# A change to a kernel

A Trainium2 kernel in raw Bass. Each change is traced through the code before it is run; then its result is given, and at the end why.

## The kernel

This version passes the check below. Parts that the changes do not touch are left out, as marked.

~~~python
from contextlib import ExitStack
import numpy as np
import concourse.bass as bass
from concourse import mybir
F32 = mybir.dt.float32
F32R = mybir.dt.float32r
I32 = mybir.dt.int32
U32 = mybir.dt.uint32
ALU = mybir.AluOpType
ACT = mybir.ActivationFunctionType
AX = mybir.AxisListType
P = 128
D = 128
NB, T = 16, 512
NC = T // P
H, HD, NS = 8, 64, 64
NQ = H // 2
DI = H * HD
DZ = 2 * D
NK = DZ // P
E, TOPK = 12, 3
HID = 512
NH = HID // P
NG = E * D // T
EG = E // NG
NR = 3
B2ROW = 32
DTROW = 64
LOROW = 32
LN_EPS = 1e-5
MIX_USES = (
    [("xT", "xT", 1), ("dtB", "dt_raw", 1), ("BC", "BC", 1)]
    + [(f"z{k}", "silu", k + 1) for k in range(NK)]
    + [(f"X{c}", "Xd", c + 1) for c in range(NC)]
    + [(f"zg{q}", "zg", q + 1) for q in range(NQ)]
    + [("G", "Gm", 1), ("cum", "cumexp", 1), ("ends", "ends", 1)]
    + [(f"st{c}", "state", c + 1) for c in range(NC - 1)]
    + [("seg0", "segexp", 1)]
    + [u for q in range(NQ) for u in (
        (f"decb{q}", "decb", q + 1), (f"inter{q}", "inter", q + 1), (f"XT{q}", "skip", q + 1),
        (f"seg{2 * q + 1}", "segexp", 2 * q + 2), (f"seg{2 * q + 2}", "segexp", 2 * q + 3), (f"intra{q}", "y", q + 1))
       if u[0] != f"seg{2 * NQ}"]
    + [("out", "v", 1)]
)
MIX_USE = {u[0]: n for n, u in enumerate(MIX_USES)}
NX = 3
class Batch:
    def __init__(self, reg, off):
        self.reg, self.off = reg, off
    def prev(self):
        return Batch(self.reg, self.off - 1)
    def index(self):
        if self.reg is None:
            return self.off
        return self.reg + self.off if self.off else self.reg
class Product:
    def __init__(self, sem, name, n, step=1):
        self.sem, self.name, self.n, self.step = sem, name, n, step
        self.done = 0
def layer_program(nc, x, Wz, Win, Wzg, Wout, dt_bias, A_log, D_param, P_w, U1T, U2T, U3T, W1T, W2T, b2, out):
    ctx = ExitStack()
    with ctx:
        def sb(name, shape, dt=F32):
            return ctx.enter_context(nc.sbuf_tensor(name, shape, dt))
        w1_hi, w1_lo = sb("w1_hi", [P, E, HID], F32R), sb("w1_lo", [P, E, HID], F32R)
        w2_hi, w2_lo = sb("w2_hi", [P, NH, E * D], F32R), sb("w2_lo", [P, NH, E * D], F32R)
        wbc_hi, wbc_lo = sb("wbc_hi", [P, 2 * NS], F32R), sb("wbc_lo", [P, 2 * NS], F32R)
        wz_hi, wz_lo = sb("wz_hi", [P, DZ], F32R), sb("wz_lo", [P, DZ], F32R)
        wx_hi, wx_lo = sb("wx_hi", [P, DI], F32R), sb("wx_lo", [P, DI], F32R)
        wzg_hi, wzg_lo = sb("wzg_hi", [P, NK, DI], F32R), sb("wzg_lo", [P, NK, DI], F32R)
        wbdt = sb("wbdt", [P, P])
        wout = sb("wout", [P, NQ, D])
        router = sb("router", [P, P])
        b2_sb = sb("b2_sb", [NS, D])
        ident, upper = sb("ident", [P, P]), sb("upper", [P, P])
        strict_r = sb("strict_r", [P, P], F32R)
        pick_f, pick = sb("pick_f", [P, E]), sb("pick", [P, E], F32R)
        pairs = sb("pairs", [P, DI], F32R)
        iota_i, iota_e = sb("iota_i", [P, E], I32), sb("iota_e", [P, E])
        bias_b, neg_a, d_col = sb("bias_b", [P, H]), sb("neg_a", [P, H]), sb("d_col", [P, NQ])
        x_in = sb("x_in", [P, NC, D])
        xT = sb("xT", [P, T])
        xT_hi, xT_lo = sb("xT_hi", [P, T], F32R), sb("xT_lo", [P, T], F32R)
        BT, CT = sb("BT", [NS, T]), sb("CT", [NS, T])
        B_tok = sb("B_tok", [P, NC, NS])
        Xd = sb("Xd", [P, NC, DI])
        Ua_hi, Ua_lo = sb("Ua_hi", [P, T], F32R), sb("Ua_lo", [P, T], F32R)
        Gm = sb("Gm", [P, NC, P])
        Wt = sb("Wt", [P, 2, 2 * T])
        S = sb("S", [NS, NC - 1, DI])
        pw, ut = S[:, 0, 0:D], S[:, 0, D:2 * D]
        decb = sb("decb", [P, T])
        yt = sb("yt", [P, T])
        zg = sb("zg", [P, NQ, T])
        dt_s = sb("dt_s", [P, 6, NC * H])
        delta, a = sb("delta", [P, NC, H]), sb("a", [P, NC, H])
        a_hi, a_lo = sb("a_hi", [P, NC, H], F32R), sb("a_lo", [P, NC, H], F32R)
        ends = sb("ends", [P, (NC - 1) * H])
        total = sb("total", [NS, NC * H])
        silu = Wt[:, 0, :].rearrange("p (k t) -> p k t", k=NK)
        pairs_f = Wt[:, 1, 0:DI]
        strict = Wt[:, 0, 0:P]
        Xde = Wt[:, :, :].rearrange("p a b -> p (a b)")[:, 0:(NC - 1) * DI].rearrange("p (c n) -> p c n", c=NC - 1)
        rows = sb("rows", [P, T])
        rows_s = sb("rows_s", [P, T], F32R)
        fbuf = sb("fbuf", [P, 4, T])
        x1 = fbuf[:, 0, :].rearrange("p (c d) -> p c d", c=NC)
        x1T = fbuf[:, 1, :]
        acc = sb("acc", [P, NC, D])
        acc_odd = sb("acc_odd", [P, D])
        wide = [fbuf[:, 2, :], fbuf[:, 3, :]]
        sp_hi, sp_lo = sb("sp_hi", [P, NH, T], F32R), sb("sp_lo", [P, NH, T], F32R)
        lg = fbuf[:, 3, 0:NC * NR * E].rearrange("p (g e) -> p g e", e=E)
        mx = fbuf[:, 3, NC * NR * E:NC * NR * (E + 8)].rearrange("p (g e) -> p g e", e=8)
        ix = sb("ix", [P, NC * NR, 8], U32)
        hot = fbuf[:, 2, 0:TOPK * NC * NR * E].rearrange("p (k g e) -> p k g e", k=TOPK, g=NC * NR)
        ssum, srec = sb("ssum", [P, NC * NR]), sb("srec", [P, NC * NR])
        dw2_new, dw2 = sb("dw2_new", [P, NC, E]), sb("dw2", [P, NC, E])
        dwpad = sb("dwpad", [P, NC, DTROW])
        st6, mv, nrm = sb("st6", [P, NC, 6]), sb("mv", [P, NC, 2]), sb("nrm", [P, 6, NC])
        xb = [ctx.enter_context(nc.psum_tensor(f"mix_bank{n}", [P, T], F32)) for n in range(NX)]
        hb = [ctx.enter_context(nc.psum_tensor(f"exp_bank{n}", [P, T], F32)) for n in range(NH)]
        rb = ctx.enter_context(nc.psum_tensor("row_bank", [P, T], F32))
        prods = {}
        def product(name, n, step=1):
            prods[name] = Product(ctx.enter_context(nc.semaphore(name)), name, n, step)
        for name, n in dict(
            ps_xT=1, xT=1, xT_lo=1, ps_dtB=1, dt_raw=1, dt_v=15, dt_s=2, dt_q=1, a_split=1, ps_BC=1, BC=1,
            ps_z=NK, tanh=NK, silu=NK, silu_hi=NK, silu_lo=NK, ps_X=NC, Xd=NC, ps_zg=NQ, zg=NQ,
            ps_G=1, Gm=1, ps_cum=1, cumexp=1, cum_hi=1, cum_lo=1, ps_ends=1, ends=1, Xde=NC - 1,
            ps_st=NC - 1, state=NC - 1, st_tmp=NC - 2, ps_decb=NQ, decb=NQ, Ua=2 * NQ, Ua_lo=2 * NQ, ps_seg=2 * NQ, segexp=2 * NQ,
            W=2 * NQ, ps_inter=NQ, inter=NQ, ps_XT=NQ, skip=NQ, ps_intra=NQ, y=NQ, gated=NQ, ps_out=1, v=1,
            ln1_v=7, ln1_s=2, x1=1, ps_x1T=1, x1T=1, ps_lg=1, lg=1, rt_v=8, rt_s=1, dw=1, ps_dwT=1, dwT=1, dw_hi=1,
            dw_lo=1, ps_row=E, xw=E, xw_hi=E, xw_lo=E, ps_h=E - 1, ps_h_full=NH, gelu=NH, gelu_hi=NH, gelu_lo=NH // 2, gelu_lo_v=NH // 2, ps_b2=1, acc=1,
            ps_y=NC * NG, comb=NC * (E + 1), ln2_v=7, ln2_s=2, o=1,
        ).items():
            product(name, n)
        product("x_in", 1, 16)
        product("stored", 1, 16)
        sems = {n: ctx.enter_context(nc.semaphore("set_" + n)) for n in
                ("mix_w", "win", "wbdt", "small", "decay_par", "ring0", "ring1", "ring2", "ring3", "w_hi", "w_lo0", "w_lo1", "masks", "cast", "chain", "alog", "ps_r", "router", "pad")}
        waited = {}
        def wait(eng, name, b, k=None):
            p = prods[name]
            v = b.off * p.n * p.step + (p.n if k is None else k) * p.step
            seen = waited.setdefault(id(eng), {})
            if (b.reg is None and v <= 0) or seen.get(name, -10**9) >= v:
                return
            seen[name] = v
            eng.wait_ge(p.sem, v if b.reg is None else b.reg * (p.n * p.step) + v)
        def alone(eng):
            eng.nop(nofuse=True)
        def sig(name, ins):
            p = prods[name]
            p.done += 1
            ins.then_inc(p.sem, p.step)
        def link(eng, name, b, ins, count):
            count[0] += 1
            sig(name, ins)
            wait(eng, name, b, count[0])
        def mm3(ps, pairs, start=True, stop=True, before=lambda j: None):
            last = None
            n = len(pairs)
            for j, (s_hi, s_lo, m_hi, m_lo) in enumerate(pairs):
                before(j)
                nc.tensor.matmul(ps, s_hi, m_hi, start=start and j == 0, stop=False)
                nc.tensor.matmul(ps, s_hi, m_lo, start=False, stop=False)
                last = nc.tensor.matmul(ps, s_lo, m_hi, start=False, stop=stop and j == n - 1)
            return last
        def mix_bank(b, use):
            n = MIX_USE[use]
            if n >= NX:
                before, owner = n - NX, b
            else:
                before, owner = max(m for m in range(len(MIX_USES)) if m % NX == n), b.prev()
            _, reader, k = MIX_USES[before]
            wait(nc.tensor, reader, owner, k)
            return xb[n % NX]
        def bank_of(use):
            return xb[MIX_USE[use] % NX]
        tok = lambda c: slice(c * P, (c + 1) * P)
        PE, DVE, AC, PO, SP = nc.tensor, nc.vector, nc.scalar, nc.gpsimd, nc.sync
        NW = 2 * E
        RING = 4
# ... lines 185 to 187 left out
        def w_tile(k):
            if k < E:
                return W1T[:, k, :], w1_hi[:, k, :], w1_lo[:, k, :]
            kc, g = divmod(k - E, NG)
            cols = slice(g * T, (g + 1) * T)
            return W2T[kc * P:(kc + 1) * P, cols], w2_hi[:, kc, cols], w2_lo[:, kc, cols]
        def setup(eng):
            if eng is SP:
# ... lines 196 to 201 left out
                for k in range(NW):
                    if k == RING:
                        for j in range(2):
                            SP.dma_start(d_col[j * HD:(j + 1) * HD, :],
                                         D_param.rearrange("(q j) -> j q", j=2)[j, :].partition_broadcast(HD),
                                         allow_slow_non_contiguous=True).then_inc(sems["small"], 16)
                        SP.dma_start(wout[:, :, :], Wout.rearrange("(q p) n -> p q n", p=P)).then_inc(sems["small"], 16)
                        SP.dma_start(pw, P_w[:, :]).then_inc(sems["small"], 16)
                        SP.wait_ge(sems["pad"], 2)
                        for r, u in enumerate((U1T, U2T, U3T)):
                            SP.dma_start(ut[:, r * E:(r + 1) * E], u[:, :]).then_inc(sems["small"], 16)
                        SP.dma_start(b2_sb[B2ROW:B2ROW + E, :], b2[:, :]).then_inc(sems["small"], 16)
                    if k >= RING:
# ... lines 215 to 218 left out
            if eng is PO:
                PO.memset(wbdt[:, :], 0.0).then_inc(sems["pad"], 1)
                PO.memset(ut, 0.0).then_inc(sems["pad"], 1)
                for m, v in ((ident[:, :], 0.0), (upper[:, :], 1.0), (strict, 1.0)):
                    PO.memset(m, v).then_inc(sems["masks"], 1)
                PO.memset(pick_f[:, :], 0.0).then_inc(sems["masks"], 1)
                PO.memset(pairs_f, 0.0).then_inc(sems["masks"], 1)
                PO.memset(dwpad[:, :, :], 0.0).then_inc(sems["masks"], 1)
                PO.memset(decb[:, 0:P], 0.0).then_inc(sems["masks"], 1)
                PO.iota(iota_i[:, :], pattern=[[1, E]], base=0, channel_multiplier=0).then_inc(sems["masks"], 1)
                PO.wait_ge(sems["masks"], 8)
# ... lines 230 to 237 left out
                PO.affine_select(out=pairs_f, in_=pairs_f, compare_op=ALU.not_equal, fill=1.0, base=-DTROW,
                                 pattern=[[-1, H], [0, HD]], channel_multiplier=1).then_inc(sems["masks"], 1)
                PO.wait_ge(sems["masks"], 13)
                PO.affine_select(out=pick_f[:, :], in_=pick_f[:, :], compare_op=ALU.not_equal, fill=1.0, base=-LOROW,
                                 pattern=[[-1, E]], channel_multiplier=1).then_inc(sems["masks"], 1)
                PO.affine_select(out=pairs_f, in_=pairs_f, compare_op=ALU.not_equal, fill=1.0, base=-DTROW - LOROW,
                                 pattern=[[-1, H], [0, HD]], channel_multiplier=1).then_inc(sems["masks"], 1)
                PO.wait_ge(sems["decay_par"], 32)
                PO.wait_ge(sems["chain"], 4)
            if eng is DVE:
                DVE.wait_ge(sems["win"], 16)
                DVE.wait_ge(sems["pad"], 1)
                DVE.tensor_copy(wbdt[:, 0:NS], st_win[:, 0:NS]).then_inc(sems["wbdt"], 1)
                DVE.tensor_copy(wbdt[:, NS:NS + H], st_win[:, 2 * NS:2 * NS + H]).then_inc(sems["wbdt"], 1)
                win_parts = ((st_win[:, 0:2 * NS], wbc_hi[:, :], wbc_lo[:, :]), (st_win[:, 2 * NS + H:], wx_hi[:, :], wx_lo[:, :]))
                z_parts = ((st_wz, wz_hi[:, :], wz_lo[:, :]), (st_wzg, wzg_hi[:, :, :], wzg_lo[:, :, :]))
                for n, parts in enumerate((win_parts, z_parts)):
                    if n == 1:
                        DVE.wait_ge(sems["mix_w"], 32)
                        DVE.tensor_scalar(st_wzg, st_wzg, 0.5, None, ALU.mult).then_inc(sems["chain"], 1)
                        DVE.wait_ge(sems["chain"], 2)
                    for src, hi, _ in parts:
# ... lines 260 to 266 left out
                DVE.tensor_copy(pick[:, :], pick_f[:, :]).then_inc(sems["cast"], 1)
                DVE.tensor_copy(pairs[:, :], pairs_f).then_inc(sems["cast"], 1)
                DVE.tensor_copy(iota_e[:, :], iota_i[:, :]).then_inc(sems["cast"], 1)
                for c in range(NC):
                    DVE.tensor_copy(rows_s[:, tok(c)], decb[:, 0:P]).then_inc(sems["cast"], 1)
                DVE.wait_ge(sems["cast"], 8 + NC)
            if eng is PE:
                PE.wait_ge(sems["masks"], 15)
        def neg_a_ready(eng):
            if eng is AC:
                AC.wait_ge(sems["decay_par"], 32)
                AC.activation(neg_a[:, :], neg_a[:, :], ACT.Exp).then_inc(sems["alog"], 1)
            if eng is DVE:
                DVE.wait_ge(sems["alog"], 1)
                DVE.tensor_scalar(neg_a[:, :], neg_a[:, :], -1.0, None, ALU.mult).then_inc(sems["chain"], 1)
        def router_product(eng):
            if eng is PE:
                PE.wait_ge(sems["small"], 16 * 8)
                PE.wait_ge(sems["pad"], 2)
                PE.matmul(rb[:, 0:P], pw, ut, start=True, stop=True).then_inc(sems["ps_r"], 1)
            if eng is DVE:
                DVE.wait_ge(sems["ps_r"], 1)
                DVE.tensor_copy(router[:, :], rb[:, 0:P]).then_inc(sems["router"], 1)
        def split_expert_weights(eng, ks):
            for k in ks:
                _, hi, lo = w_tile(k)
                if eng is AC:
                    AC.wait_ge(sems[f"ring{k % RING}"], 16 * (k // RING + 1))
                    AC.copy(hi, fbuf[:, k % RING, :]).then_inc(sems["w_hi"], 1)
                if eng is (PO, DVE)[k % 2]:
                    eng.wait_ge(sems["w_hi"], k + 1)
                    eng.tensor_tensor(lo, fbuf[:, k % RING, :], hi.bitcast(F32), ALU.subtract).then_inc(sems[f"w_lo{k % 2}"], 1)
        def expert_weights_ready(eng):
            if eng in (PE, DVE, AC):
                eng.wait_ge(sems["w_lo0"], NW // 2)
                eng.wait_ge(sems["w_lo1"], NW // 2)
                eng.wait_ge(sems["w_hi"], NW)
            if eng is PE:
                eng.wait_ge(sems["router"], 1)
# ... lines 306 to 321 left out
        def mix_dt(eng, b):
# ... lines 323 to 331 left out
            if eng is AC:
                wait(AC, "ps_dtB", b)
                wait(AC, "ps_st", b.prev())
                AC.copy(B_tok[:, :, :], ps[:, :, 0:NS])
                wait(AC, "Xd", b.prev())
                sig("dt_raw", AC.copy(delta[:, :, :], ps[:, :, NS:NS + H]))
                wait(AC, "dt_v", b, 4)
                sig("dt_s", AC.activation(e, e, ACT.Exp))
                wait(AC, "dt_v", b, 5)
                sig("dt_s", AC.activation(m, u, ACT.Ln))
# ... lines 342 to 344 left out
            if eng is PO:
                n = [0]
                def step(ins):
                    link(PO, "dt_v", b, ins, n)
                    alone(PO)
                wait(PO, "dt_raw", b)
                step(PO.tensor_tensor(delta[:, :, :], delta[:, :, :], bias_b[:, :].unsqueeze(1).to_broadcast([P, NC, H]),
                                      ALU.add))
                step(PO.tensor_scalar(e, flat, 0.0, None, ALU.min))
                step(PO.tensor_scalar(flat, flat, 0.0, None, ALU.max))
                step(PO.tensor_tensor(e, e, flat, ALU.subtract))
                wait(PO, "dt_s", b, 1)
                alone(PO)
                step(PO.tensor_scalar(u, e, 1.0, None, ALU.add))
                step(PO.tensor_scalar(den, u, -1.0, None, ALU.add))
                step(PO.tensor_scalar(one, den, 0.0, None, ALU.is_equal))
                step(PO.tensor_tensor(den, den, one, ALU.add))
                wait(PO, "dt_q", b)
                step(PO.tensor_tensor(q, q, e, ALU.mult))
                wait(PO, "dt_s", b, 2)
                step(PO.tensor_tensor(q, q, m, ALU.mult))
                step(PO.tensor_tensor(one, one, e, ALU.mult))
                step(PO.tensor_tensor(q, q, one, ALU.add))
                step(PO.tensor_tensor(flat, flat, q, ALU.add))
                wait(PO, "ps_ends", b.prev())
                wait(PO, "Ua", b.prev())
                wait(PO, "Ua_lo", b.prev())
                step(PO.tensor_tensor(a[:, :, :], delta[:, :, :], neg_a[:, :].unsqueeze(1).to_broadcast([P, NC, H]), ALU.mult))
                step(PO.tensor_copy(a_hi[:, :, :], a[:, :, :]))
                sig("a_split", PO.tensor_tensor(a_lo[:, :, :], a[:, :, :], a_hi[:, :, :].bitcast(F32), ALU.subtract))
        def mix_bc(eng, b):
            if eng is PE:
                wait(PE, "xT_lo", b)
                ps = mix_bank(b, "BC")
                sig("ps_BC", mm3(ps[:, :], [(wbc_hi[:, :], wbc_lo[:, :], xT_hi[:, :], xT_lo[:, :])]))
            if eng is AC:
                wait(AC, "ps_BC", b)
                wait(AC, "ps_G", b.prev())
                wait(AC, "ps_inter", b.prev())
                AC.copy(BT[:, :], bank_of("BC")[0:NS, :])
                sig("BC", AC.copy(CT[:, :], bank_of("BC")[NS:2 * NS, :]))
        def mix_load_next(eng, b):
            if eng is SP:
                wait(SP, "ps_xT", b)
                wait(SP, "x1", b)
                sig("x_in", SP.dma_start(x_in[:, :, :], x_rows(Batch(b.reg, b.off + 1))))
        def x_rows(b):
            return x[b.index()].rearrange("(c p) d -> p c d", p=P) if b.reg is None else \
                x[bass.ds(b.index(), 1), :, :].rearrange("o (c p) d -> p (o c) d", p=P)
        def out_rows(b):
            return out[b.index()].rearrange("(c p) d -> p c d", p=P) if b.reg is None else \
                out[bass.ds(b.index(), 1), :, :].rearrange("o (c p) d -> p (o c) d", p=P)
        def mix_z(eng, b):
            for k in range(NK):
                if eng is PE:
                    wait(PE, "xT_lo", b)
                    ps = mix_bank(b, f"z{k}")
                    w = slice(k * P, (k + 1) * P)
                    sig("ps_z", mm3(ps[:, :], [(wz_hi[:, w], wz_lo[:, w], xT_hi[:, :], xT_lo[:, :])]))
                if eng is AC:
                    wait(AC, "ps_z", b, k + 1)
                    wait(AC, "ps_intra", b.prev())
                    sig("tanh", AC.activation(silu[:, k, :], bank_of(f"z{k}")[:, :], ACT.Tanh, scale=0.5))
                if eng is DVE:
                    wait(DVE, "tanh", b, k + 1)
                    sig("silu", DVE.scalar_tensor_tensor(silu[:, k, :], silu[:, k, :], 1.0, bank_of(f"z{k}")[:, :],
                                                         ALU.add, ALU.mult))
        def mix_silu_split(eng, b):
            for k in range(NK):
                if eng is AC:
                    wait(AC, "silu", b, k + 1)
                    wait(AC, "ps_y", b.prev().prev())
                    sig("silu_hi", AC.copy(sp_hi[:, k, :], silu[:, k, :]))
                if eng is PO:
                    wait(PO, "silu_hi", b, k + 1)
                    sig("silu_lo", PO.tensor_tensor(sp_lo[:, k, :], silu[:, k, :], sp_hi[:, k, :].bitcast(F32),
                                                    ALU.subtract))
        def mix_X(eng, b, cs):
            for c in cs:
                if eng is PE:
                    ps = mix_bank(b, f"X{c}")
                    sig("ps_X", mm3(ps[:, :], [(xT_hi[:, tok(c)], xT_lo[:, tok(c)], wx_hi[:, :], wx_lo[:, :])]))
                if eng is DVE:
                    wait(DVE, "ps_X", b, c + 1)
                    wait(DVE, "ps_intra", b.prev())
                    wait(DVE, "a_split", b)
                    sig("Xd", DVE.tensor_tensor(
                        Xd[:, c, :].rearrange("p (h n) -> p h n", h=H),
                        bank_of(f"X{c}")[:, :].rearrange("p (h n) -> p h n", h=H),
                        delta[:, c, :].unsqueeze(2).to_broadcast([P, H, HD]), ALU.mult))
        def mix_zg(eng, b):
            for q in range(NQ):
                if eng is PE:
                    wait(PE, "silu_lo", b)
                    ps = mix_bank(b, f"zg{q}")
                    w = slice(q * P, (q + 1) * P)
                    sig("ps_zg", mm3(ps[:, :], [(wzg_hi[:, k, w], wzg_lo[:, k, w], sp_hi[:, k, :], sp_lo[:, k, :])
                                                for k in range(NK)]))
                if eng is AC:
                    wait(AC, "ps_zg", b, q + 1)
                    wait(AC, "ps_out", b.prev())
                    sig("zg", AC.copy(zg[:, q, :], bank_of(f"zg{q}")[:, :]))
        def mix_scores(eng, b):
            if eng is PE:
                wait(PE, "BC", b)
                ps = mix_bank(b, "G")
                for c in range(NC):
                    last = PE.matmul(ps[:, tok(c)], BT[:, tok(c)], CT[:, tok(c)], start=True, stop=True)
                sig("ps_G", last)
                wait(PE, "a_split", b)
                ps = mix_bank(b, "cum")
                for c in range(1, NC):
                    last = PE.matmul(ps[DTROW:DTROW + H, tok(c - 1)], a[:, c, :], upper[:, :], start=True, stop=True)
                sig("ps_cum", last)
                ps = mix_bank(b, "ends")
                for part, first in ((a_hi, True), (a_lo, False)):
                    PE.matmul(ps[:, 0:(NC - 1) * H], strict_r[:, :], part[:, 0:NC - 1, :].rearrange("p c h -> p (c h)"),
                              start=first, stop=not first)
                sig("ps_ends", PE.matmul(ps[0:NS, 64:64 + NC * H], upper[:, P - 1:P].to_broadcast([P, NS]), a[:, :, :].rearrange("p c h -> p (c h)"),
                                         start=True, stop=True))
            R = slice(DTROW, DTROW + H)
            cols = (NC - 1) * P
            if eng is DVE:
                wait(DVE, "ps_G", b)
                wait(DVE, "W", b.prev())
                sig("Gm", DVE.tensor_tensor(Gm[:, :, :], bank_of("G")[:, :].rearrange("p (c t) -> p c t", c=NC),
                                            upper[:, :].unsqueeze(1).to_broadcast([P, NC, P]), ALU.mult))
                wait(DVE, "cumexp", b)
                wait(DVE, "ps_decb", b.prev())
                sig("cum_hi", DVE.tensor_copy(rows_s[R, 0:cols], rows[R, 0:cols]))
                wait(DVE, "cum_hi", b)
                sig("cum_lo", DVE.tensor_tensor(rows_s[DTROW + LOROW:DTROW + LOROW + H, 0:cols], rows[R, 0:cols],
                                                rows_s[R, 0:cols].bitcast(F32), ALU.subtract))
            if eng is AC:
                wait(AC, "ps_cum", b)
                wait(AC, "cum_lo", b.prev())
                sig("cumexp", AC.activation(rows[R, 0:cols], bank_of("cum")[R, 0:cols], ACT.Exp))
                wait(AC, "ps_ends", b)
                wait(AC, "Xde", b.prev())
                wait(AC, "state", b.prev())
                AC.activation(ends[:, :], bank_of("ends")[:, 0:(NC - 1) * H], ACT.Exp)
                sig("ends", AC.activation(total[:, :], bank_of("ends")[0:NS, 64:64 + NC * H], ACT.Exp))
            if eng is PO:
                for c in range(NC - 1):
                    wait(PO, "ends", b)
                    wait(PO, "Xd", b, c + 1)
                    wait(PO, "silu_lo", b)
                    sig("Xde", PO.tensor_tensor(
                        Xde[:, c, :].rearrange("p (h n) -> p h n", h=H), Xd[:, c, :].rearrange("p (h n) -> p h n", h=H),
                        ends[:, c * H:(c + 1) * H].unsqueeze(2).to_broadcast([P, H, HD]), ALU.mult))
        def mix_states(eng, b):
            for c in range(NC - 1):
                if eng is PE:
                    wait(PE, "Xde", b, c + 1)
                    ps = mix_bank(b, f"st{c}")
                    sig("ps_st", PE.matmul(ps[0:NS, :], B_tok[:, c, :], Xde[:, c, :], start=True, stop=True))
                if eng is DVE:
                    wait(DVE, "ps_st", b, c + 1)
                    wait(DVE, "ps_inter", b.prev())
                    if c == 0:
                        sig("state", DVE.tensor_copy(S[:, 0, :], bank_of("st0")[0:NS, :]))
                    else:
                        wait(DVE, "state", b, c)
                        sig("st_tmp", DVE.tensor_tensor(
                            S[:, c, :].rearrange("p (h n) -> p h n", h=H),
                            S[:, c - 1, :].rearrange("p (h n) -> p h n", h=H),
                            total[:, c * H:(c + 1) * H].unsqueeze(2).to_broadcast([NS, H, HD]), ALU.mult))
                        wait(DVE, "st_tmp", b, c)
                        sig("state", DVE.tensor_tensor(S[:, c, :], S[:, c, :], bank_of(f"st{c}")[0:NS, :], ALU.add))
        def mix_mask(eng, b, u, both=PO):
            HF = NC // 2
            q, f = divmod(u, 2)
            shape = [P, HF, 2, P]
            for on, name, dst, src in ((PO, "Ua", Ua_hi, a_hi), (both, "Ua_lo", Ua_lo, a_lo)):
                if eng is on:
                    wait(on, "a_split", b)
                    wait(on, "ps_seg", b if u else b.prev(), u if u else None)
                    sig(name, on.tensor_tensor(dst[:, :].rearrange("p (c j t) -> p c j t", c=HF, j=2),
                                               upper[:, :].unsqueeze(1).unsqueeze(1).to_broadcast(shape),
                                               src[:, f * HF:(f + 1) * HF, 2 * q:2 * q + 2].bitcast(F32).unsqueeze(3)
                                               .to_broadcast(shape), ALU.mult))
        def mix_decay(eng, b, u, lo_on=PO):
            q, f = divmod(u, 2)
            HF = NC // 2
            cs = slice(f * HF, (f + 1) * HF)
            half = slice(f * T, (f + 1) * T)
            if eng is PE:
                wait(PE, "Ua", b, u + 1)
                wait(PE, "Ua_lo", b, u + 1)
                ps = mix_bank(b, f"seg{u}")
                PE.matmul(ps[:, :], strict_r[:, :], Ua_hi[:, :], start=True, stop=False)
                sig("ps_seg", PE.matmul(ps[:, :], strict_r[:, :], Ua_lo[:, :], start=False, stop=True))
            if u + 1 < 2 * NQ:
                mix_mask(eng, b, u + 1, lo_on)
            if eng is AC:
                wait(AC, "ps_seg", b, u + 1)
                wait(AC, "ps_st", b)
                if q >= 2:
                    wait(AC, "ps_intra", b, q - 1)
                sig("segexp", AC.activation(Wt[:, q % 2, half], bank_of(f"seg{u}")[:, :], ACT.Exp))
            if eng is DVE:
                wait(DVE, "segexp", b, u + 1)
                wv = Wt[:, q % 2, half].rearrange("p (c j t) -> p c j t", c=HF, j=2)
                sig("W", DVE.tensor_tensor(wv, wv, Gm[:, cs, :].unsqueeze(2).to_broadcast([P, HF, 2, P]), ALU.mult))
        def mix_skip(eng, b, q):
            R = slice(DTROW, DTROW + LOROW + H)
            cols = (NC - 1) * P
            if eng is PE:
                wait(PE, "cum_lo", b)
                ps = mix_bank(b, f"decb{q}")
                sig("ps_decb", PE.matmul(ps[:, 0:cols], pairs[R, q * P:(q + 1) * P], rows_s[R, 0:cols], start=True, stop=True))
                wait(PE, "state", b)
                ps = mix_bank(b, f"inter{q}")
                for c in range(1, NC):
                    last = PE.matmul(ps[:, tok(c)], S[:, c - 1, q * P:(q + 1) * P], CT[:, tok(c)], start=True, stop=True)
                sig("ps_inter", last)
                ps = mix_bank(b, f"XT{q}")
                w = slice(q * P, (q + 1) * P)
                sig("ps_XT", mm3(ps[:, :], [(wx_hi[:, w], wx_lo[:, w], xT_hi[:, :], xT_lo[:, :])]))
            if eng is AC:
                wait(AC, "ps_decb", b, q + 1)
                wait(AC, "skip", b if q else b.prev(), q if q else None)
                sig("decb", AC.copy(decb[:, P:T], bank_of(f"decb{q}")[:, 0:cols]))
            if eng is DVE:
                wait(DVE, "ps_inter", b, q + 1)
                wait(DVE, "decb", b, q + 1)
                sig("inter", DVE.tensor_tensor(decb[:, P:T], bank_of(f"inter{q}")[:, P:T], decb[:, P:T], ALU.mult))
                wait(DVE, "ps_XT", b, q + 1)
                wait(DVE, "inter", b, q + 1)
                wait(DVE, "gated", b if q else b.prev(), q if q else None)
                sig("skip", DVE.scalar_tensor_tensor(yt[:, :], bank_of(f"XT{q}")[:, :], d_col[:, q:q + 1], decb[:, :],
                                                     ALU.mult, ALU.add))
        def mix_intra(eng, b, q):
            if eng is PE:
                wait(PE, "W", b, 2 * q + 2)
                ps = mix_bank(b, f"intra{q}")
                for c in range(NC):
                    for j in range(2):
                        h = 2 * q + j
                        at = (c * 2 + j) * P
                        last = PE.matmul(ps[j * HD:(j + 1) * HD, tok(c)], Xd[:, c, h * HD:(h + 1) * HD],
                                         Wt[:, q % 2, at:at + P], start=True, stop=True)
                sig("ps_intra", last)
            if eng is DVE:
                wait(DVE, "ps_intra", b, q + 1)
                wait(DVE, "skip", b, q + 1)
                sig("y", DVE.tensor_tensor(yt[:, :], bank_of(f"intra{q}")[:, :], yt[:, :], ALU.add))
                wait(DVE, "y", b, q + 1)
                wait(DVE, "zg", b, q + 1)
                sig("gated", DVE.tensor_tensor(zg[:, q, :], yt[:, :], zg[:, q, :], ALU.mult))
        def mix_out(eng, b):
            if eng is PE:
                wait(PE, "gated", b)
                ps = mix_bank(b, "out")
                for c in range(NC):
                    for q in range(NQ):
                        last = PE.matmul(ps[:, tok(c)], zg[:, q, tok(c)], wout[:, q, :], start=(q == 0), stop=(q == NQ - 1))
                sig("ps_out", last)
            if eng is DVE:
                wait(DVE, "ps_out", b)
                sig("v", DVE.tensor_tensor(x_in[:, :, :], bank_of("out")[:, :].rearrange("p (c d) -> p c d", c=NC),
                                           x_in[:, :, :], ALU.add))
        def norm_stats(eng, b, pre, src):
            veps, lnv, r0 = (nrm[:, k, :] for k in range(3))
# ... lines 609 to 618 left out
            if eng is AC:
# ... lines 620 to 622 left out
                sig(pre + "_s", AC.activation(r0, lnv, ACT.Exp, scale=-0.5))
        def norm_apply(eng, b, pre, src, dst, done, before_write):
            veps, lnv, r0, t0, t1, rstd = (nrm[:, k, :] for k in range(6))
            if eng is DVE:
# ... lines 627 to 639 left out
        def route_norm(eng, b):
            if eng is DVE:
                wait(DVE, "v", b)
            norm_stats(eng, b, "ln1", x_in)
            norm_apply(eng, b, "ln1", x_in, x1, "x1", lambda: wait(DVE, "acc", b.prev()))
        def route_transpose(eng, b):
            if eng is PE:
                wait(PE, "x1", b)
                wait(PE, "acc", b.prev())
                for c in range(NC):
                    last = PE.transpose(rb[:, tok(c)], x1[:, c, :], ident[:, :])
                sig("ps_x1T", last)
            if eng is AC:
                wait(AC, "ps_x1T", b)
                wait(AC, "xw", b.prev())
                sig("x1T", AC.copy(x1T, rb[:, :]))
# ... lines 656 to 668 left out
        def route_weights(eng, b):
            NGR = NC * NR
# ... lines 671 to 724 left out
        def expert_prep(eng, b, e):
            expert_row(eng, b, e)
            expert_split(eng, b, e)
# ... lines 728 to 792 left out
        def expert_b2(eng, b):
            R = slice(B2ROW, B2ROW + E)
# ... lines 795 to 805 left out
        def expert_out(eng, b, c, gs=range(NG)):
# ... lines 807 to 816 left out
                    def gelu_ready(k):
                        if m == 0:
                            wait(PE, ("gelu_lo", "gelu_lo_v")[k % 2], b, k // 2 + 1)
# ... lines 820 to 837 left out
        def expert_norm_stats(eng, b):
            if eng is DVE:
                wait(DVE, "comb", b)
            norm_stats(eng, b, "ln2", acc)
        def expert_norm(eng, b):
            norm_apply(eng, b, "ln2", acc, acc, "o", lambda: None)
            store(eng, b)
        def store(eng, b):
            if eng is SP:
                wait(SP, "o", b)
                sig("stored", SP.dma_start(out_rows(b), acc[:, :, :]))
        def experts(eng, b, es, ahead):
            for e in es:
                while ahead[0] <= min(e + 2, E - 1):
                    expert_prep(eng, b, ahead[0])
                    ahead[0] += 1
                expert_in(eng, b, e)
        def body(eng, b, front_next, norm_before=True):
            p, nxt = b.prev(), Batch(b.reg, b.off + 1)
            ahead = [4]
# ... lines 858 to 992 left out
        def _(eng):
            program(SP)
        @block.tensor
        def _(eng):
            program(PE)
        @block.vector
        def _(eng):
            program(DVE)
        @block.scalar
        def _(eng):
            program(AC)
        @block.gpsimd
        def _(eng):
            program(PO)
# ... lines 1007 to 1009 left out
def kernel(L0_attn_x, L0_attn_Wz, L0_attn_Win, L0_attn_Wzg, L0_attn_Wout, L0_attn_dt_bias, L0_attn_A_log,
# ... lines 1011 to 1024 left out
    aps = [nc.dram_tensor("in_" + k, v.shape, mybir.dt.from_np(v.dtype), kind="ExternalInput").ap() for k, v in arrays.items()]
    res = nc.dram_tensor("result", (NB, T, D), F32, kind="ExternalOutput").ap()
# ... lines 1027 to 1030 left out
~~~

## The check

Each version is built for the chip and then run in the instruction-level simulator with its race detector on. The run must end, and the outputs must be finite and agree with the reference within bounds. A version can fail by a data race, a semaphore race, a deadlock, NaN or inf, wrong values, a read of memory that it has not written, or a refusal by the build. The simulator fills memory that was never written with NaN and refuses most reads of bytes that still belong to an earlier tile.

## Change 1, to the kernel above

~~~diff
--- before.py
+++ after.py
@@ -33,17 +33,19 @@
     + [(f"z{k}", "silu", k + 1) for k in range(NK)]
     + [(f"X{c}", "Xd", c + 1) for c in range(NC)]
     + [(f"zg{q}", "zg", q + 1) for q in range(NQ)]
-    + [("G", "Gm", 1), ("cum", "cumexp", 1), ("ends", "ends", 1)]
-    + [(f"st{c}", "state", c + 1) for c in range(NC - 1)]
+    + [("G0", "Gm", 1), ("G1", "Gm", 1), ("cum", "cumexp", 1), ("ends", "ends", 1)]
+    + [("st01", "state", 2), ("st2", "state", 3)]
     + [("seg0", "segexp", 1)]
     + [u for q in range(NQ) for u in (
-        (f"decb{q}", "decb", q + 1), (f"inter{q}", "inter", q + 1), (f"XT{q}", "skip", q + 1),
+        (f"decb{q}", "inter", q + 1), (f"XT{q}", "skip", q + 1), (f"inter{q}", "inter", q + 1),
         (f"seg{2 * q + 1}", "segexp", 2 * q + 2), (f"seg{2 * q + 2}", "segexp", 2 * q + 3), (f"intra{q}", "y", q + 1))
        if u[0] != f"seg{2 * NQ}"]
     + [("out", "v", 1)]
 )
 MIX_USE = {u[0]: n for n, u in enumerate(MIX_USES)}
 NX = 3
+def half(c):
+    return slice(c // (NC // 2) * NS, c // (NC // 2) * NS + NS)
 class Batch:
     def __init__(self, reg, off):
         self.reg, self.off = reg, off
@@ -81,14 +83,14 @@
         x_in = sb("x_in", [P, NC, D])
         xT = sb("xT", [P, T])
         xT_hi, xT_lo = sb("xT_hi", [P, T], F32R), sb("xT_lo", [P, T], F32R)
-        BT, CT = sb("BT", [NS, T]), sb("CT", [NS, T])
+        BT, CT = sb("BT", [P, T]), sb("CT", [P, T])
         B_tok = sb("B_tok", [P, NC, NS])
         Xd = sb("Xd", [P, NC, DI])
         Ua_hi, Ua_lo = sb("Ua_hi", [P, T], F32R), sb("Ua_lo", [P, T], F32R)
         Gm = sb("Gm", [P, NC, P])
         Wt = sb("Wt", [P, 2, 2 * T])
-        S = sb("S", [NS, NC - 1, DI])
-        pw, ut = S[:, 0, 0:D], S[:, 0, D:2 * D]
+        S = sb("S", [P, NC - 1, DI])
+        pw, ut = S[0:P_w.shape[0], 0, 0:D], S[0:P_w.shape[0], 0, D:2 * D]
         decb = sb("decb", [P, T])
         yt = sb("yt", [P, T])
         zg = sb("zg", [P, NQ, T])
@@ -96,7 +98,7 @@
         delta, a = sb("delta", [P, NC, H]), sb("a", [P, NC, H])
         a_hi, a_lo = sb("a_hi", [P, NC, H], F32R), sb("a_lo", [P, NC, H], F32R)
         ends = sb("ends", [P, (NC - 1) * H])
-        total = sb("total", [NS, NC * H])
+        total = sb("total", [P, NC * H])
         silu = Wt[:, 0, :].rearrange("p (k t) -> p k t", k=NK)
         pairs_f = Wt[:, 1, 0:DI]
         strict = Wt[:, 0, 0:P]
@@ -128,7 +130,7 @@
             ps_xT=1, xT=1, xT_lo=1, ps_dtB=1, dt_raw=1, dt_v=15, dt_s=2, dt_q=1, a_split=1, ps_BC=1, BC=1,
             ps_z=NK, tanh=NK, silu=NK, silu_hi=NK, silu_lo=NK, ps_X=NC, Xd=NC, ps_zg=NQ, zg=NQ,
             ps_G=1, Gm=1, ps_cum=1, cumexp=1, cum_hi=1, cum_lo=1, ps_ends=1, ends=1, Xde=NC - 1,
-            ps_st=NC - 1, state=NC - 1, st_tmp=NC - 2, ps_decb=NQ, decb=NQ, Ua=2 * NQ, Ua_lo=2 * NQ, ps_seg=2 * NQ, segexp=2 * NQ,
+            ps_st=2, state=NC - 1, st_tmp=NC - 2, decb_in=NQ, ps_decb=NQ, decb=NQ, Ua=2 * NQ, Ua_lo=2 * NQ, ps_seg=2 * NQ, segexp=2 * NQ,
             W=2 * NQ, ps_inter=NQ, inter=NQ, ps_XT=NQ, skip=NQ, ps_intra=NQ, y=NQ, gated=NQ, ps_out=1, v=1,
             ln1_v=7, ln1_s=2, x1=1, ps_x1T=1, x1T=1, ps_lg=1, lg=1, rt_v=8, rt_s=1, dw=1, ps_dwT=1, dwT=1, dw_hi=1,
             dw_lo=1, ps_row=E, xw=E, xw_hi=E, xw_lo=E, ps_h=E - 1, ps_h_full=NH, gelu=NH, gelu_hi=NH, gelu_lo=NH // 2, gelu_lo_v=NH // 2, ps_b2=1, acc=1,
@@ -381,8 +383,11 @@
                 wait(AC, "ps_BC", b)
                 wait(AC, "ps_G", b.prev())
                 wait(AC, "ps_inter", b.prev())
-                AC.copy(BT[:, :], bank_of("BC")[0:NS, :])
-                sig("BC", AC.copy(CT[:, :], bank_of("BC")[NS:2 * NS, :]))
+                for c0 in range(0, NC, NC // 2):
+                    cols = slice(c0 * P, (c0 + NC // 2) * P)
+                    AC.copy(BT[half(c0), cols], bank_of("BC")[0:NS, cols])
+                    last = AC.copy(CT[half(c0), cols], bank_of("BC")[NS:2 * NS, cols])
+                sig("BC", last)
         def mix_load_next(eng, b):
             if eng is SP:
                 wait(SP, "ps_xT", b)
@@ -447,9 +452,9 @@
         def mix_scores(eng, b):
             if eng is PE:
                 wait(PE, "BC", b)
-                ps = mix_bank(b, "G")
-                for c in range(NC):
-                    last = PE.matmul(ps[:, tok(c)], BT[:, tok(c)], CT[:, tok(c)], start=True, stop=True)
+                ps = [mix_bank(b, g) for g in ("G1", "G0")][::-1]
+                for c in (0, 2, 1, 3):
+                    last = PE.matmul(ps[c // 2][:, tok(c)], BT[half(c), tok(c)], CT[half(c), tok(c)], start=True, stop=True)
                 sig("ps_G", last)
                 wait(PE, "a_split", b)
                 ps = mix_bank(b, "cum")
@@ -460,15 +465,18 @@
                 for part, first in ((a_hi, True), (a_lo, False)):
                     PE.matmul(ps[:, 0:(NC - 1) * H], strict_r[:, :], part[:, 0:NC - 1, :].rearrange("p c h -> p (c h)"),
                               start=first, stop=not first)
-                sig("ps_ends", PE.matmul(ps[0:NS, 64:64 + NC * H], upper[:, P - 1:P].to_broadcast([P, NS]), a[:, :, :].rearrange("p c h -> p (c h)"),
+                sig("ps_ends", PE.matmul(ps[:, 64:64 + NC * H], upper[:, P - 1:P].to_broadcast([P, P]), a[:, :, :].rearrange("p c h -> p (c h)"),
                                          start=True, stop=True))
             R = slice(DTROW, DTROW + H)
             cols = (NC - 1) * P
             if eng is DVE:
                 wait(DVE, "ps_G", b)
                 wait(DVE, "W", b.prev())
-                sig("Gm", DVE.tensor_tensor(Gm[:, :, :], bank_of("G")[:, :].rearrange("p (c t) -> p c t", c=NC),
-                                            upper[:, :].unsqueeze(1).to_broadcast([P, NC, P]), ALU.mult))
+                for n, g in enumerate(("G0", "G1")):
+                    cs = slice(n * NC // 2, (n + 1) * NC // 2)
+                    last = DVE.tensor_tensor(Gm[:, cs, :], bank_of(g)[:, :].rearrange("p (c t) -> p c t", c=NC)[:, cs, :],
+                                             upper[:, :].unsqueeze(1).to_broadcast([P, NC // 2, P]), ALU.mult)
+                sig("Gm", last)
                 wait(DVE, "cumexp", b)
                 wait(DVE, "ps_decb", b.prev())
                 sig("cum_hi", DVE.tensor_copy(rows_s[R, 0:cols], rows[R, 0:cols]))
@@ -483,7 +491,7 @@
                 wait(AC, "Xde", b.prev())
                 wait(AC, "state", b.prev())
                 AC.activation(ends[:, :], bank_of("ends")[:, 0:(NC - 1) * H], ACT.Exp)
-                sig("ends", AC.activation(total[:, :], bank_of("ends")[0:NS, 64:64 + NC * H], ACT.Exp))
+                sig("ends", AC.activation(total[:, :], bank_of("ends")[:, 64:64 + NC * H], ACT.Exp))
             if eng is PO:
                 for c in range(NC - 1):
                     wait(PO, "ends", b)
@@ -493,24 +501,28 @@
                         Xde[:, c, :].rearrange("p (h n) -> p h n", h=H), Xd[:, c, :].rearrange("p (h n) -> p h n", h=H),
                         ends[:, c * H:(c + 1) * H].unsqueeze(2).to_broadcast([P, H, HD]), ALU.mult))
         def mix_states(eng, b):
-            for c in range(NC - 1):
-                if eng is PE:
-                    wait(PE, "Xde", b, c + 1)
-                    ps = mix_bank(b, f"st{c}")
-                    sig("ps_st", PE.matmul(ps[0:NS, :], B_tok[:, c, :], Xde[:, c, :], start=True, stop=True))
-                if eng is DVE:
-                    wait(DVE, "ps_st", b, c + 1)
+            if eng is PE:
+                for use, cs in (("st01", (0, 1)), ("st2", (2,))):
+                    ps = mix_bank(b, use)
+                    for c in cs:
+                        wait(PE, "Xde", b, cs[-1] + 1)
+                        last = PE.matmul(ps[half(c + 1), :], B_tok[:, c, :], Xde[:, c, :], start=True, stop=True)
+                    sig("ps_st", last)
+            if eng is DVE:
+                for c in range(NC - 1):
+                    ps = bank_of("st2" if c == 2 else "st01")[half(c + 1), :]
+                    wait(DVE, "ps_st", b, 2 if c == 2 else 1)
                     wait(DVE, "ps_inter", b.prev())
                     if c == 0:
-                        sig("state", DVE.tensor_copy(S[:, 0, :], bank_of("st0")[0:NS, :]))
+                        sig("state", DVE.tensor_copy(S[half(1), 0, :], ps))
                     else:
                         wait(DVE, "state", b, c)
                         sig("st_tmp", DVE.tensor_tensor(
-                            S[:, c, :].rearrange("p (h n) -> p h n", h=H),
-                            S[:, c - 1, :].rearrange("p (h n) -> p h n", h=H),
-                            total[:, c * H:(c + 1) * H].unsqueeze(2).to_broadcast([NS, H, HD]), ALU.mult))
+                            S[half(c + 1), c, :].rearrange("p (h n) -> p h n", h=H),
+                            S[half(c), c - 1, :].rearrange("p (h n) -> p h n", h=H),
+                            total[half(c), c * H:(c + 1) * H].unsqueeze(2).to_broadcast([NS, H, HD]), ALU.mult))
                         wait(DVE, "st_tmp", b, c)
-                        sig("state", DVE.tensor_tensor(S[:, c, :], S[:, c, :], bank_of(f"st{c}")[0:NS, :], ALU.add))
+                        sig("state", DVE.tensor_tensor(S[half(c + 1), c, :], S[half(c + 1), c, :], ps, ALU.add))
         def mix_mask(eng, b, u, both=PO):
             HF = NC // 2
             q, f = divmod(u, 2)
@@ -551,16 +563,19 @@
             cols = (NC - 1) * P
             if eng is PE:
                 wait(PE, "cum_lo", b)
-                ps = mix_bank(b, f"decb{q}")
-                sig("ps_decb", PE.matmul(ps[:, 0:cols], pairs[R, q * P:(q + 1) * P], rows_s[R, 0:cols], start=True, stop=True))
-                wait(PE, "state", b)
-                ps = mix_bank(b, f"inter{q}")
-                for c in range(1, NC):
-                    last = PE.matmul(ps[:, tok(c)], S[:, c - 1, q * P:(q + 1) * P], CT[:, tok(c)], start=True, stop=True)
-                sig("ps_inter", last)
+                psd = mix_bank(b, f"decb{q}")
+                sig("decb_in", PE.matmul(psd[:, 0:cols], pairs[R, q * P:(q + 1) * P], rows_s[R, 0:cols], start=True, stop=True))
                 ps = mix_bank(b, f"XT{q}")
                 w = slice(q * P, (q + 1) * P)
                 sig("ps_XT", mm3(ps[:, :], [(wx_hi[:, w], wx_lo[:, w], xT_hi[:, :], xT_lo[:, :])]))
+                wait(PE, "state", b)
+                wait(PE, "decb_in", b, q + 1)
+                ps = mix_bank(b, f"inter{q}")
+                for c, dst in ((2, ps[:, tok(2)]), (1, psd[:, cols:T]), (3, ps[:, tok(3)])):
+                    last = PE.matmul(dst, S[half(c), c - 1, q * P:(q + 1) * P], CT[half(c), tok(c)], start=True, stop=True)
+                    if c == 1:
+                        sig("ps_decb", last)
+                sig("ps_inter", last)
             if eng is AC:
                 wait(AC, "ps_decb", b, q + 1)
                 wait(AC, "skip", b if q else b.prev(), q if q else None)
@@ -568,7 +583,8 @@
             if eng is DVE:
                 wait(DVE, "ps_inter", b, q + 1)
                 wait(DVE, "decb", b, q + 1)
-                sig("inter", DVE.tensor_tensor(decb[:, P:T], bank_of(f"inter{q}")[:, P:T], decb[:, P:T], ALU.mult))
+                DVE.tensor_tensor(decb[:, P:2 * P], bank_of(f"decb{q}")[:, cols:T], decb[:, P:2 * P], ALU.mult)
+                sig("inter", DVE.tensor_tensor(decb[:, 2 * P:T], bank_of(f"inter{q}")[:, 2 * P:T], decb[:, 2 * P:T], ALU.mult))
                 wait(DVE, "ps_XT", b, q + 1)
                 wait(DVE, "inter", b, q + 1)
                 wait(DVE, "gated", b if q else b.prev(), q if q else None)
~~~

### Trace

1. The hunks, in order.
   - MIX_USES: G becomes G0 and G1, the three st uses become st01 and st2, XT moves before inter, and decb's freeing reader becomes "inter". `half(c)` is added.
   - BT, CT, S and total grow from 64 to 128 partitions. pw and ut are cut to P_w's rows.
   - `ps_st` goes from 3 to 2 per batch. `decb_in` (4) is new.
   - mix_bc makes four AC copies. Scores go to two banks in the order 0, 2, 1, 3. Gm is two DVE ops. The total matmul and its exp cover 128 partitions.
   - mix_states puts c=0,1 in one bank by partition half and moves S between halves.
   - mix_skip places chunk 1 of inter in the decb bank, with `ps_decb` raised there. The inter product is two DVE ops.

2. Bank numbering. Uses 0-12 are unchanged: xT, dtB, BC, z0-1, X0-3, zg0-3. Then come G0=13, G1=14, cum=15, ends=16, st01=17, st2=18, seg0=19, decb0=20, XT0=21, inter0=22, seg1=23, seg2=24, intra0=25, decb1=26. The last group is decb3=38, XT3=39, inter3=40, seg7=41, intra3=42, out=43. The total stays 44, so the batch-to-batch owners stay 42, 43 and 41.

3. Score banks. G0 is bank 1 after zg1, and G1 is bank 2 after zg2. `for g in ("G1", "G0")` first waits zg 3. The G0 wait for zg 2 is then already met, and `[::-1]` gives ps[0]=G0. Chunks 0 and 1 read rows 0-63 and write bank 1. Chunks 2 and 3 read rows 64-127 and write bank 2. Can two row tiles meet in one bank? The Trainium skill's PSUM page says they must not, and here each tile has its own bank.

4. Does `ps_G` on chunk 3 cover chunk 1, which is in another row tile? The skill's TensorE page says matmuls start and end in program order, so one increment on the last matmul suffices. Gm then reads bank 1 columns 0:256 and bank 2 columns 256:512, which are exactly those written. Its signal sits on the second op of an in-order engine. ends (bank 1) waits Gm, as does st01 (bank 2). Neither Gm op needs ends or st01, so no cycle arises.

5. BT and CT. half(0)=0:64 receives columns 0:256, and half(2)=64:128 receives 256:512. BT comes from bank rows 0:64 and CT from rows 64:128. Readers use half(c), tok(c): c=1 takes rows 0:64 columns 128:256, and c=3 takes rows 64:128 columns 384:512. Both regions are written. The old contents are guarded by `wait(AC, "ps_G", b.prev())` and `wait(AC, "ps_inter", b.prev())`. The signal is on the fourth copy, and ScalarE's queue is strict FIFO.

6. total. The stationary operand is upper's last column broadcast to [P, P], giving M=128, N=32 at columns 64:96. Its start flag clears bits over the whole bank, but the group in columns 0:24 has ended and its data stays. All 128 rows of total are written before `ends` rises.

7. States. half(c+1) for c=0,1,2 is 0:64, 64:128, 64:128. st01 writes bank 2 rows 0-63 and rows 64-127 from full-K matmuls. These are different quadrants, so neither start flag disturbs the other.
   - c=0: S[0:64,0] is copied from ps rows 0:64.
   - c=1: S[64:128,1] = S[0:64,0] * total[0:64,8:16], then ps rows 64:128 are added.
   - c=2: S[64:128,2] = S[64:128,1] * total[64:128,16:24], then st2 rows 64:128 are added.

   In each op the inputs share a start quadrant. Is an output at another partition legal? The already passing cum_lo op reads partition 64 and writes 96 on this engine. Starts 0 and 64 fit 64 rows.

8. Counts. `ps_st` is raised twice, after Xde 2 and after Xde 3. DVE waits 1, 1, 2. The AC waits on `ps_st` without k use p.n=2, so they cover all three products. DVE's read of total follows through ps_st, Xde and ends. The state and st_tmp waits (c, c) separate the dependent DVE ops.

9. pw and ut. The DMA `SP.dma_start(pw, P_w[:, :])` formerly filled a 64-row pw, so P_w has 64 rows if the shapes matched, and the slice is unchanged. ut's memset and the U DMAs cover those same rows. kernel's array shapes are left out.

10. mix_skip, q=0. decb0 is bank 2, after st01 (state 2). Its matmul reads rows 64-103 and writes columns 0:384. Chunk 1 of inter reads rows 0-63 and writes columns 384:512 of the same bank. Could the two row tiles collide? `wait(PE, "decb_in", b, q + 1)` lies between them and holds until the first has completed. Chunks 2 and 3 both use rows 64-127 and bank 1. The start flag of chunk 1 clears bits only, so columns 0:384 keep the finished decay rows.

11. Readers of that bank. AC copies columns 0:384 after `ps_decb`, now on chunk 1, while chunk 3 may write bank 1, a different bank. DVE waits ps_inter and decb before reading columns 384:512, so AC's read has ended. decb[:, P:2P] pairs with chunk 1, and 2P:T with inter columns 256:512. Bank 2 is next taken by seg1, which waits for inter 1, raised on the second in-order DVE op. A reader left at "decb" would have freed it early; the table was altered to "inter".

12. Remaining releases for q=0. XT0 (bank 0) waits state 3, inter0 (bank 1) waits segexp 1, seg2 waits skip 1, intra0 waits inter 1. For q=1: decb1 waits segexp 2, XT1 segexp 3, inter1 y 1, seg3 inter 2. For q=3: decb3 waits segexp 6, XT3 segexp 7, inter3 y 3, seg7 inter 4, intra3 inter 4, out seg7's segexp 8.

13. Can delaying `ps_decb` close a loop? AC's decb q now needs the state product and y of q-1. Both come from stages before skip q in the table. y 1 needs intra0, issued before decb1, and W 2, which needs segexp 2. seg1 waits inter 1, which needs decb 1, ps_inter and nothing from seg1. Within one common call order no cycle is found. That order is in body and program, which are left out.

14. Reuse across batches. cum_hi waits ps_decb of the previous batch, which follows the rows_s matmul on PE. S waits ps_inter, raised on chunk 3 after chunks 2 and 1. xT's reuse wait is in mix_x, left out; XT keeps its own signal.

15. Names and space. `half` in mix_decay is a local slice there, and the functions calling half(c) assign no such name. Per-partition bytes of BT, CT, S and total do not change, since a tensor with fewer partitions already reserved them on all 128. The semaphores in the printed lines go from 100 to 101; the core has 256, of which some are reserved.

16. Weighing. No printed line yields a fault. The riskiest access is chunk 1 of inter written into the decb bank from another row tile, closed by the decb_in wait, with the reader change to "inter" guarding the later overwrite. The residual risk is the hidden call order. The forecast is that the version passes.

Verdict before the run: it passes the check (chance of passing: 85 in 100).

### Result

The version passed the check.

## Why change 1 passed

A near version failed with a data race:

~~~text
PsumBankConflict: PSUM bank conflict (core 0): PE WRITE(mix_bank2) and the earlier PE WRITE(mix_bank2) both use PSUM bank 2, partitions 0-31, and nothing orders them: the earlier instruction is PE instruction #70 and engine PE is only synchronized with PE instructions through #69. PSUM collision: two Tensor Engine matmuls from different row tiles (stationary operands at SBUF partitions 64 and 0, tiling mode 64x128) write the same PSUM bank quadrant (partitions 0-127 and 0-127) without ordering. The PE array runs different row tiles of one tiling mode concurrently; on trn2 this is NRT error 1004 (PSUM_COLLISION) at 4 or more fp32 columns per matmul and silently wrong sums at 1-2 columns.
[cut]
~~~

From that version to this one:

~~~diff
--- before.py
+++ after.py
@@ -131,5 +131,5 @@
             ps_z=NK, tanh=NK, silu=NK, silu_hi=NK, silu_lo=NK, ps_X=NC, Xd=NC, ps_zg=NQ, zg=NQ,
             ps_G=1, Gm=1, ps_cum=1, cumexp=1, cum_hi=1, cum_lo=1, ps_ends=1, ends=1, Xde=NC - 1,
-            ps_st=2, state=NC - 1, st_tmp=NC - 2, ps_decb=NQ, decb=NQ, Ua=2 * NQ, Ua_lo=2 * NQ, ps_seg=2 * NQ, segexp=2 * NQ,
+            ps_st=2, state=NC - 1, st_tmp=NC - 2, decb_in=NQ, ps_decb=NQ, decb=NQ, Ua=2 * NQ, Ua_lo=2 * NQ, ps_seg=2 * NQ, segexp=2 * NQ,
             W=2 * NQ, ps_inter=NQ, inter=NQ, ps_XT=NQ, skip=NQ, ps_intra=NQ, y=NQ, gated=NQ, ps_out=1, v=1,
             ln1_v=7, ln1_s=2, x1=1, ps_x1T=1, x1T=1, ps_lg=1, lg=1, rt_v=8, rt_s=1, dw=1, ps_dwT=1, dwT=1, dw_hi=1,
@@ -453,5 +453,5 @@
             if eng is PE:
                 wait(PE, "BC", b)
-                ps = mix_bank(b, "G0"), mix_bank(b, "G1")
+                ps = [mix_bank(b, g) for g in ("G1", "G0")][::-1]
                 for c in (0, 2, 1, 3):
                     last = PE.matmul(ps[c // 2][:, tok(c)], BT[half(c), tok(c)], CT[half(c), tok(c)], start=True, stop=True)
@@ -565,9 +565,10 @@
                 wait(PE, "cum_lo", b)
                 psd = mix_bank(b, f"decb{q}")
-                PE.matmul(psd[:, 0:cols], pairs[R, q * P:(q + 1) * P], rows_s[R, 0:cols], start=True, stop=True)
+                sig("decb_in", PE.matmul(psd[:, 0:cols], pairs[R, q * P:(q + 1) * P], rows_s[R, 0:cols], start=True, stop=True))
                 ps = mix_bank(b, f"XT{q}")
                 w = slice(q * P, (q + 1) * P)
                 sig("ps_XT", mm3(ps[:, :], [(wx_hi[:, w], wx_lo[:, w], xT_hi[:, :], xT_lo[:, :])]))
                 wait(PE, "state", b)
+                wait(PE, "decb_in", b, q + 1)
                 ps = mix_bank(b, f"inter{q}")
                 for c, dst in ((2, ps[:, tok(2)]), (1, psd[:, cols:T]), (3, ps[:, tok(3)])):
~~~

The easiest place to break is `mix_skip`. `decb{q}` now shares its bank with chunk 1 of the inter product. The decay matmul has its stationary operand in `pairs[R, ...]`, rows 64-103. Chunk 1 has it in `S[half(1), 0, ...]`, rows 0-63. By the use table both go to bank 2 for every q, as uses 20, 26, 32 and 38.

The message gives the rule, as does the Trainium skill's PSUM page: two row tiles of one tiling mode may not write one bank quadrant unordered. Disjoint columns do not help. The full-row XT matmuls issued between the two did not satisfy the checker.

The near version lacks `sig("decb_in", ...)` and `wait(PE, "decb_in", b, q + 1)`. Its message names `mix_bank2`, stationary partitions 64 and 0, and an earlier #70 with PE synchronized only through #69. The pair is likely decb0 and chunk 1 of inter0. PE had already waited for segexp 1 through `mix_bank(b, f"inter{q}")`, so #69 is likely seg0's last matmul and #70 the decay matmul.

In this version the wait needs q + 1 completed decay matmuls in the batch. The other differing line, `for g in ("G1", "G0")`, requires the same zg counts and keeps one row tile per score bank, so it is not what closes the race.

The trace in hindsight. Step 10 decided it: it named rows 64-103 against 0-63 in bank 2 and closed the question with the `decb_in` wait.

Step 12 is false in two places. "intra3 inter 4": use 42 follows use 39, XT3, so it waits skip 4. "out seg7's segexp 8": use 43 follows use 40, inter3, so it waits inter 4. Neither slip touches the bank 2 pair.

Step 13 rested on the call order in `body` and `program`, step 14 partly on `mix_x`, and step 9 on shapes made in `kernel`, all left out. The pass settles those doubts for the simulator; nothing was run on a chip.

To carry over. When a matmul is moved into a bank quadrant that another matmul also writes, compare the start partitions of their stationary operands; if the row tiles differ and the tiling mode is the same, look for a completion wait or an explicit drain between them, even where the columns are disjoint.
